# Start-up of the ScalarE stream: an early Silu activation, the shared scratch tile and the first row statistics and weight sums

A Trainium2 kernel in raw Bass, reviewed for correctness before it was run.

## The reference

~~~python
import numpy as np
import jax
import jax.numpy as jnp
def _softmax(x, axis=-1):
    return jax.nn.softmax(x, axis=axis)
def _gelu(x):
    return jax.nn.gelu(x, approximate=True)
def _silu(x):
    return jax.nn.silu(x)
def _sigmoid(x):
    return jax.nn.sigmoid(x)
def _layernorm(x, axis=-1, eps=1e-05):
    m = jnp.mean(x, axis=axis, keepdims=True)
    v = jnp.var(x, axis=axis, keepdims=True)
    return (x - m) / jnp.sqrt(v + eps)
def _scatter_add(tgt, idx, src, axis=0):
    return tgt.at[idx].add(src)
def _segment_sum(src, seg, n):
    return jax.ops.segment_sum(src, seg, n)
kernel_name = 'mk_prb_d1_jaxref_r4_40b166'
def setup_inputs(seed: int=0):
    np.random.seed(seed)
    _w = jnp.asarray
    def _L0_attn_setup():
        import jax, jax.numpy as jnp
        import numpy as np
        import math
        FACTOR = 1
        key = jax.random.key(seed)
        x = jax.random.normal(key, (8, 128, 1024), dtype=jnp.float32)
        return {'x': x}
    _L0_attn_in = _L0_attn_setup()
    def _L0_ffn_setup():
        import jax, jax.numpy as jnp
        import numpy as np
        _TRIPLES = [(1, 2, 3), (1, 4, 5), (1, 7, 6), (2, 4, 6), (2, 5, 7), (3, 4, 7), (3, 6, 5)]
        def _oct_struct():
            S = np.zeros((8, 8, 8), np.float32)
            S[0, 0, 0] = 1.0
            for i in range(1, 8):
                S[0, i, i] = 1.0
                S[i, 0, i] = 1.0
                S[i, i, 0] = -1.0
            for a, b, c in _TRIPLES:
                for x, y, z in ((a, b, c), (b, c, a), (c, a, b)):
                    S[x, y, z] = 1.0
                    S[y, x, z] = -1.0
            return jnp.asarray(S)
        S_OCT = _oct_struct()
        N_EMBD = 1024
        HIDDEN = 2732
        def ternary_dequant(W):
            scale = jnp.mean(jnp.abs(W))
            Wq = scale * jnp.clip(jnp.round(W / scale), -1.0, 1.0)
            return W + jax.lax.stop_gradient(Wq - W)
        def oct_ternary_linear(xp, W):
            Wq = ternary_dequant(W)
            M = jnp.einsum('jik,jod->koid', S_OCT, Wq)
            return jnp.einsum('...id,koid->...ko', xp, M)
        key = jax.random.key(seed)
        k1, k2, k3, k4 = jax.random.split(key, 4)
        B, T = (2, 512)
        d8, h8 = (N_EMBD // 8, HIDDEN // 8)
        std_in = 1.0 / np.sqrt(N_EMBD)
        std_h = 1.0 / np.sqrt(HIDDEN)
        return {'x': jax.random.normal(k1, (B, T, N_EMBD), jnp.float32), 'w_gate': jax.random.normal(k2, (8, h8, d8), jnp.float32) * std_in, 'w_up': jax.random.normal(k3, (8, h8, d8), jnp.float32) * std_in, 'w_down': jax.random.normal(k4, (8, d8, h8), jnp.float32) * std_h}
    _L0_ffn_in = _L0_ffn_setup()
    _d = {'L0_attn_x': _L0_attn_in['x'], 'L0_ffn_w_gate': _L0_ffn_in['w_gate'], 'L0_ffn_w_up': _L0_ffn_in['w_up'], 'L0_ffn_w_down': _L0_ffn_in['w_down']}
    _x0 = _d['L0_attn_x']
    _d['L0_attn_x'] = jax.random.normal(jax.random.fold_in(jax.random.key(seed), 1), (1, 2048, 1024), dtype=_x0.dtype)
    del _x0
    return _d
def reference(L0_attn_x, L0_ffn_w_gate, L0_ffn_w_up, L0_ffn_w_down):
    def _L0_attn_ref(x):
        import jax, jax.numpy as jnp
        import numpy as np
        import math
        FACTOR = 1
        B, C, L = x.shape
        xh = x[:, None]
        f = jnp.fft.rfft(xh, axis=-1)
        corr = jnp.fft.irfft(f * jnp.conj(f), n=L, axis=-1)
        top_k = int(FACTOR * math.log(L))
        weights, delay = jax.lax.top_k(corr, top_k)
        tmp_corr = jax.nn.softmax(weights, axis=-1)
        init_index = jnp.arange(L)
        idx = (init_index[None, None, None, None, :] + delay[..., None]) % L
        pattern = jnp.take_along_axis(xh[:, :, :, None, :], idx, axis=-1)
        delays_agg = jnp.sum(pattern * tmp_corr[..., None], axis=-2)
        return delays_agg[:, 0]
    def _L0_ffn_ref(x, w_gate, w_up, w_down):
        import jax, jax.numpy as jnp
        import numpy as np
        _TRIPLES = [(1, 2, 3), (1, 4, 5), (1, 7, 6), (2, 4, 6), (2, 5, 7), (3, 4, 7), (3, 6, 5)]
        def _oct_struct():
            S = np.zeros((8, 8, 8), np.float32)
            S[0, 0, 0] = 1.0
            for i in range(1, 8):
                S[0, i, i] = 1.0
                S[i, 0, i] = 1.0
                S[i, i, 0] = -1.0
            for a, b, c in _TRIPLES:
                for x, y, z in ((a, b, c), (b, c, a), (c, a, b)):
                    S[x, y, z] = 1.0
                    S[y, x, z] = -1.0
            return jnp.asarray(S)
        S_OCT = _oct_struct()
        N_EMBD = 1024
        HIDDEN = 2732
        def ternary_dequant(W):
            scale = jnp.mean(jnp.abs(W))
            Wq = scale * jnp.clip(jnp.round(W / scale), -1.0, 1.0)
            return W + jax.lax.stop_gradient(Wq - W)
        def oct_ternary_linear(xp, W):
            Wq = ternary_dequant(W)
            M = jnp.einsum('jik,jod->koid', S_OCT, Wq)
            return jnp.einsum('...id,koid->...ko', xp, M)
        B, T, D = x.shape
        xp = x.reshape(B, T, 8, D // 8)
        gate = oct_ternary_linear(xp, w_gate).reshape(B, T, -1)
        up = oct_ternary_linear(xp, w_up).reshape(B, T, -1)
        h = jax.nn.silu(gate) * up
        hp = h.reshape(B, T, 8, h.shape[-1] // 8)
        out = oct_ternary_linear(hp, w_down).reshape(B, T, D)
        return out
    x = L0_attn_x
    xn = _layernorm(x, axis=-1)
    x = x + _L0_attn_ref(xn) + _L0_ffn_ref(xn, L0_ffn_w_gate, L0_ffn_w_up, L0_ffn_w_down)
    return x
_drawn_inputs = setup_inputs
def setup_inputs(seed=0):
    import zlib
    import numpy as np
    out = dict(_drawn_inputs(seed))
    spreads = {}
    factors = {}
    for name, (base, spread) in spreads.items():
        noise = np.random.default_rng([zlib.crc32(name.encode()), seed]).standard_normal(out[name].shape)
        drawn = base * np.exp(spread * noise) if base else spread * noise
        out[name] = jnp.asarray(drawn.astype(out[name].dtype))
    for name, factor in factors.items():
        out[name] = (out[name] * factor).astype(out[name].dtype)
    return out
~~~

## The kernel before

This version failed with a data race:

~~~text
RaceCondition: Single-core race (core 0)
WRITE(junk) without proper synchronization with prior op WRITE(junk) which is Activation instruction #5, but this WRITE is only synchronized with Activation instructions through #0.
Prior Instruction I-6959 : ACT Activation wait:S[zeroed]>=1 out=[dt.float16@junk_set:[[1024, 128], [1, 1]]] in=[dt.float32@few_set:[[24, 128], [1, 1]], 0, 1, 0] func=ActivationFunctionType.Silu 
Current Instruction I-6961 : ACT Activation wait:S[x_in0]>=16 out=[dt.float16@junk_set:[[1024, 128], [1, 1024]], dt.float32@sm_set:[[16, 128], [1, 1]]] in=[dt.float32@xr_set:[[2048, 128], [1, 1024]], 0, 1, 0] func=ActivationFunctionType.Copy  update:S[sum_done]++1
~~~

Parts that the change does not touch are left out, as marked.

~~~python
def octonion_ffn_attention_kernel(nc, x, w_gate, w_up, w_down, dft, lag, out):
    import concourse.bass as bass
    from concourse import mybir
    from contextlib import ExitStack
    F32, F16, I32 = mybir.dt.float32, mybir.dt.float16, mybir.dt.int32
    ALU, ACT, AX = mybir.AluOpType, mybir.ActivationFunctionType, mybir.AxisListType
    P = 128
    ROWS, D = x.shape
    NJ, HB, DB = w_gate.shape
    NC = 3
    CH = -(-HB // NC)
    WIDE = tuple(len(range(c, HB, NC)) for c in range(NC))
    T = 256
    NT = T // P
    G = ROWS // T
    NTILE = ROWS // P
    N_W = NJ * HB * DB
    EPS = 1e-5
    XS = 512.0
    HS = 2.0 ** -7
    POWER = 1.0 / 4096.0
    MARGIN = 112.0
    LAG_SCALE = 16.0
    NL = lag.shape[2]
    NQ = dft.shape[1]
    TOP = 6
    STEPS = 35
    UP_SPECTRAL = (((0, 0, 10), (0, 11, 12), (1, 1, 13), (1, 10, 11), (2, 4, 8), (2, 15, 14), (3, 5, 15), (3, 14, 9)),
                   ((0, 6, 12), (0, 7, 8), (1, 12, 13), (1, 13, 9), (2, 2, 14), (2, 3, 10), (3, 8, 15), (3, 9, 11)))
    UP_TERMS = (((0, 18, 1), (0, 19, 5), (1, 20, 3), (1, 23, 6), (2, 16, 2), (2, 21, 4), (3, 17, 7), (3, 22, 0)),
                ((0, 19, 1), (0, 20, 6), (1, 18, 4), (1, 23, 2), (2, 21, 0), (2, 22, 5), (3, 16, 7), (3, 17, 3)))
    DOWN_SPECTRAL = (((0, 2, 9), (0, 9, 13), (1, 3, 12), (1, 8, 8), (2, 6, 11), (2, 13, 15), (3, 7, 14), (3, 12, 10)),
                     ((0, 0, 15), (0, 11, 8), (1, 1, 9), (1, 10, 14), (2, 4, 13), (2, 15, 10), (3, 5, 11), (3, 14, 12)))
    DOWN_TERMS = (((0, 20, 2), (0, 23, 7), (1, 16, 1), (1, 17, 5), (2, 18, 3), (2, 21, 4), (3, 19, 6), (3, 22, 0)),
                  ((0, 21, 2), (0, 24, 4), (1, 19, 0), (1, 20, 7), (2, 22, 5), (2, 23, 1), (3, 18, 6), (3, 25, 3)))
    UP_EIGHTS = ((16, 0, 1, 1), (17, 1, 3, -1), (20, 4, 2, 1), (22, 6, 2, -1))
    DOWN_EIGHTS = ((16, 0, 4, 1), (20, 4, 2, -1), (22, 6, 2, 1), (24, 0, 2, -1))
    NS, NSD = 24, 26
    units = [("T", 0, 0), ("S", 0), ("X", 0, 0), ("X", 0, 1), ("T", 1, 0), ("S", 1)]
    units += [("G", 0, 0, 0), ("G", 0, 0, 1), ("U", 0, 0, 0), ("U", 0, 0, 1), ("T", 0, 1), ("T", 1, 1), ("F", 0)]
    units += [("G", 0, 1, 0), ("U", 0, 1, 0), ("G", 0, 1, 1), ("U", 0, 1, 1), ("T", 0, 2), ("T", 1, 2)]
    units += [("X", 1, 0), ("S", 2), ("X", 1, 1)]
    units += [("G", 0, 2, 0), ("U", 0, 2, 0), ("G", 0, 2, 1), ("U", 0, 2, 1), ("F", 1), ("T", 2, 0), ("T", 2, 1), ("T", 2, 2)]
    for g in range(1, G):
        for c in range(NC):
            units += [("G", g, c, 0), ("U", g, c, 0), ("G", g, c, 1), ("U", g, c, 1)]
            if c < 2:
                units += [("N", g - 1, c)]
                if g < G - 1:
                    units += [("X", g + 1, c)]
            elif g < G - 1:
                units += [("F", g + 1)]
        if g == G - 1:
            units += [("R",)]
    units += [("-", i) for i in range(4)] + [("N", G - 1, 0), ("N", G - 1, 1)]
    N = len(units)
    place = {u: n for n, u in enumerate(units)}
    def rank(kinds):
        return {u: i for i, u in enumerate(u for u in units if u[0] in kinds)}
    prod_no = rank("GUN")
    quad_no = rank("GUNX")
    x_no, f_no, t_no, s_no = rank("X"), rank("F"), rank("T"), rank("S")
    g_no, u_no, n_no = rank("G"), rank("U"), rank("N")
    LAST = len(u_no) - 1
    halves, free_after = {}, {}
    spare = [(i, None) for i in range(8)]
    for u in units:
        if u[0] == "G" and u[3] == 0:
            two = sorted(spare[:2])
            spare = spare[2:]
            halves[u[1:3]] = tuple(i for i, _ in two)
            free_after[u[1:3]] = [n for _, n in two if n]
        if u[0] == "N":
            spare += [(halves[u[1], c][u[2]], u) for c in range(NC)]
    sum_at, var_at, rstd_at, norm_at, dot_at = {}, {}, {}, {}, {}
    for g in range(2, G):
        a, b = g - 2, g - 1
        sum_at[place["U", a, 2, 0]], sum_at[place["G", a, 2, 1]] = (g, 0), (g, 1)
        var_at[place["U", a, 2, 1]], var_at[place["F", b]] = (g, 0), (g, 1)
        rstd_at[u_no["U", a, 2, 1]] = g
        norm_at[place["G", b, 0, 1]], norm_at[place["U", b, 0, 1]] = (g, 0), (g, 1)
        dot_at[place["N", b - 1, 0]], dot_at[place["X", g, 0]] = (g, 0), (g, 1)
    dot_at[place["T", 1, 0]], dot_at[place["S", 1]] = (0, 0), (0, 1)
    sum_at[place["U", 0, 0, 1]], sum_at[place["T", 0, 1]] = (1, 0), (1, 1)
    var_at[place["T", 1, 1]], var_at[place["F", 0]] = (1, 0), (1, 1)
    rstd_at[2] = 1
    norm_at[place["U", 0, 1, 1]], norm_at[place["T", 0, 2]] = (1, 0), (1, 1)
    dot_at[place["X", 1, 0]], dot_at[place["S", 2]] = (1, 0), (1, 1)
    bound_at = place["N", G - 2, 1]
    ctx = ExitStack()
    with ctx:
        def sb(name, shape, dt):
            return ctx.enter_context(nc.sbuf_tensor(name, shape, dt))
        def sem(name):
            return ctx.enter_context(nc.semaphore(name))
        wg = sb("wg", [P, NC, NS, P], F16)
        wu = sb("wu", [P, NC, NS, P], F16)
        wd = sb("wd", [CH, NSD, NC, DB], F16)
        xop = sb("xop", [P, 2, 2 * NJ, 2, T], F16)
        hop = sb("hop", [P, 8, 2 * NJ, 2, P], F16)
        hx = sb("hx", [P, 4, 4, T], F32)
        hs = sb("hs", [CH, 8, T], F32)
        pk = sb("pk", [P, 2, 2, T], F32)
        bd = sb("bd", [P, 2, 2, T], F32)
        xr = sb("xr", [P, NT, D], F32)
        zx = sb("zx", [P, NT, D], F32)
        junk = sb("junk", [P, D], F16)
        dj = sb("dj", [P, D // 2], F16)
        fold1 = sb("fold1", [P, T], F16)
        pw = sb("pw", [P, NQ, T], F16)
        dft_sb = sb("dft_sb", [P, NQ, NQ * P], F16)
        lag_sb = sb("lag_sb", [P, NQ, NL], F16)
        ident = sb("ident", [P, P], F32)
        ones = sb("ones", [P, P], F32)
        few = sb("few", [P, 24], F32)
        asum = few[:, 0:6].rearrange("p (m i) -> p m i", i=2)
        tot, thr = few[:, 6:9], few[:, 9:12]
        gsc, ngsc, hsc, nhsc, osc, nosc, fs = [few[:, i:i + 1] for i in range(12, 19)]
        sm = sb("sm", [P, NTILE], F32)
        nm = sb("nm", [P, NTILE], F32)
        vr = sb("vr", [P, NTILE], F32)
        r0 = sb("r0", [P, NT], F32)
        rr = sb("rr", [P, NT], F32)
        rs = sb("rs", [P, NTILE], F32)
        nmrs = sb("nmrs", [P, NTILE], F32)
        onep = sb("onep", [P, NTILE], F32)
        mh = sb("mh", [P, NT], F32)
        dmin = sb("dmin", [P, NTILE], F32)
        dots = sb("dots", [P, NTILE], F32)
        hb = sm
        flag = sb("flag", [P, 1], I32)
        raw = hop[:, :, :, :, :].rearrange("p a f l t -> p (a f l t)").bitcast(F32)
        stage = [raw[:, 7168:7168 + NJ * NC * DB], raw[:, 10240:10240 + NJ * NC * DB], raw[:, 13312:13312 + NJ * HB]]
        up_stage = [stage[m].rearrange("p (j c d) -> p j c d", j=NJ, c=NC) for m in range(2)]
        down_stage = stage[2].rearrange("p (j h) -> p j h", j=NJ)
        small = zx[:, :, :].rearrange("p t d -> p (t d)").bitcast(F16)
        wt = [small[:, 1024 * i:1024 * (i + 1)].rearrange("p (j d) -> p j d", j=NJ) for i in range(2)]
        tt = [small[:, 2048 + 1024 * i:3072 + 1024 * i].rearrange("p (k v d) -> p k v d", k=4, v=2) for i in range(2)]
        abs_junk = hx[:, :, :, :].rearrange("p a i t -> p (a i t)").bitcast(F16)
        slow = raw
        slow_x = slow[:, 0:D]
        slow_out = slow[:, D:2 * D]
        slow_corr = slow[:, 2 * D:3 * D]
        slow_w = slow[:, 3 * D:4 * D]
        slow_xx = slow[:, 4 * D:6 * D]
        slow_acc = slow[:, 6 * D:7 * D]
        slow_junk = slow[:, 7 * D:8 * D]
        slow_mask = slow[:, 8 * D:9 * D]
        slow_top = slow[:, 9 * D:9 * D + 8]
        slow_neg = slow[:, 9 * D + 8:9 * D + 9]
        slow_st = slow[:, 9 * D + 16:9 * D + 32]
        acc = ctx.enter_context(nc.psum_tensor("acc", [P, 4, 2, 512], F32))
        def bank_pair(n, rows=P):
            return acc[0:rows, n % 4, :, :]
        x_in = [sem(f"x_in{t}") for t in range(NT)]; zx_in = [sem(f"zx_in{t}") for t in range(NT)]
        w_in = [sem(f"w_in{m}") for m in range(3)]; tab_in = sem("tab_in"); out_st = sem("out_st")
        const_done = sem("const_done"); pchain = sem("pchain"); zeroed = sem("zeroed"); row_zero = sem("row_zero"); padded = sem("padded")
        abs_done = [sem(f"abs_done{m}") for m in range(3)]
        total_mm = sem("total_mm"); total_read = sem("total_read"); thr_done = [sem(f"thr_done{m}") for m in range(3)]
        wt_mm = sem("wt_mm"); sign_done = sem("sign_done"); tern_done = sem("tern_done"); pairs_done = sem("pairs_done")
        slots_done = sem("slots_done"); eights_done = sem("eights_done"); scales_done = sem("scales_done")
        x_mm = sem("x_mm"); spec_mm = sem("spec_mm"); term_mm = sem("term_mm"); dft_mm = sem("dft_mm"); lag_mm = sem("lag_mm"); flag_mm = sem("flag_mm")
        copied = sem("copied"); l1_done = sem("l1_done"); y_done = sem("y_done")
        xhi_done = sem("xhi_done"); xhs_done = sem("xhs_done"); xlo_done = sem("xlo_done"); x_ready = sem("x_ready"); fold_done = sem("fold_done")
        silu_done = sem("silu_done"); h_done = sem("h_done"); hhi_done = sem("hhi_done"); h_free = sem("h_free")
        hpair_done = sem("hpair_done"); hs_done = sem("hs_done"); hhs_done = sem("hhs_done"); h_ready = sem("h_ready")
        sum_done = sem("sum_done"); mean_done = sem("mean_done"); var_done = sem("var_done");
        newton = sem("newton"); ln_done = sem("ln_done"); norm_done = sem("norm_done"); dot_done = sem("dot_done")
        power_done = sem("power_done"); bound_done = sem("bound_done"); z_done = sem("z_done"); tail_pair = sem("tail_pair"); tail_sum = sem("tail_sum"); tail_ready = sem("tail_ready"); out_done = sem("out_done")
        chain = sem("chain"); flag_sum = sem("flag_sum"); flag_done = sem("flag_done"); dve_tick = sem("dve_tick")
        s_sem = {n: sem("slow_" + n) for n in ("x_in", "ex_in", "dve", "act", "st", "ob")}
        s_lag = sem("slow_lag"); s_add = sem("slow_add")
        x_rows = x.rearrange("(n p) d -> n p d", p=P)
        out_rows = out.rearrange("(n p) d -> n p d", p=P)
        block = ctx.enter_context(nc.Block())
        def half_of(c_halves, first, level):
            a, b = c_halves
            return hop[0:CH, a:b + 1:b - a, first:first + 4, level, :]
        def by_tile(a):
            return a.rearrange("p i (b t) -> p b i t", t=P)
        @block.sync
        def _(sp):
            for t in range(NT):
                sp.dma_start(xr[:, t, :], x_rows[t, :, :]).then_inc(x_in[t], 16)
            for lo, hi in ((0, 96), (96, 112), (112, 113)):
                if lo == 96:
                    sp.wait_ge(row_zero, 2)
                sp.dma_start(stage[1][lo:hi, :].rearrange("p (j e) -> p j e", j=NJ),
                             w_up[:, NC * lo:NC * hi, :].rearrange("j (p c) d -> p j (c d)", c=NC)).then_inc(w_in[1], 16)
            sp.dma_start(stage[1][113:114, :].rearrange("p (j e) -> p j e", j=NJ)[:, :, 0:2 * DB],
                         w_up[:, NC * 113:HB, :].rearrange("j (p c) d -> p j (c d)", c=2)).then_inc(w_in[1], 16)
            sp.dma_start(down_stage, w_down.rearrange("j o h -> o j h")).then_inc(w_in[2], 16)
            sp.dma_start(dft_sb[:, :, :], dft).then_inc(tab_in, 16)
            sp.dma_start(lag_sb[:, :, :], lag).then_inc(tab_in, 16)
            def load_x(g):
                sp.wait_ge(x_mm, x_no["X", g - 1, 1] + 1)
                sp.wait_ge(dot_done, NT * g)
                for t in range(NT):
                    sp.dma_start(xr[:, t, :], x_rows[NT * g + t, :, :]).then_inc(x_in[t], 16)
            load_x(1)
            load_x(2)
            sp.wait_ge(slots_done, len(t_no))
            sp.wait_ge(eights_done, len(t_no))
            for t in range(NT):
                sp.dma_start(zx[:, t, :], x_rows[t, :, :]).then_inc(zx_in[t], 16)
            for g in range(G):
                for t in range(NT):
                    k = NT * g + t
                    sp.wait_ge(out_done, k + 1)
                    sp.dma_start(out_rows[k, :, :], zx[:, t, :]).then_inc(out_st, 16)
                    if g < G - 1:
                        sp.wait_ge(out_st, 16 * (k + 1))
                        sp.dma_start(zx[:, t, :], x_rows[k + NT, :, :]).then_inc(zx_in[t], 16)
                    if t == 0 and g + 3 < G:
                        load_x(g + 3)
            sp.wait_ge(out_st, 16 * NTILE)
            sp.nop()
        @block.tensor
        def _(pe):
            pe.wait_ge(const_done, 2)
            def bank_free(u):
                kind = u[0]
                if kind == "G":
                    pe.wait_ge(silu_done, g_no[u] + 1)
                elif kind == "U":
                    pe.wait_ge(h_done, u_no[u] + 1)
                elif kind == "N":
                    pe.wait_ge(out_done, n_no[u] + 1)
                elif kind == "X":
                    pe.wait_ge(x_ready, x_no[u] + 1)
                elif kind == "F":
                    pe.wait_ge(bound_done, f_no[u] + 1)
                elif kind == "T":
                    pe.wait_ge(tern_done, 2 * t_no[u] + 2)
                elif kind == "S":
                    pe.wait_ge(total_read, s_no[u] + 1)
                elif kind == "R":
                    pe.wait_ge(flag_done, 1)
            def gate_up(n, u, which):
                kind, g, c, Y = u
                wm = wg if kind == "G" else wu
                first = True
                if which == 0:
                    seen = set()
                    for i, (s, slot, form) in enumerate(UP_SPECTRAL[Y]):
                        for level in range(2):
                            last = nc.tensor.matmul(acc[:, n % 4, s // 2, T * (s % 2):T * (s % 2 + 1)], wm[:, c, slot, :],
                                                    xop[:, g % 2, form, level, :], start=s // 2 not in seen, stop=i % 4 == 3 and level == 1)
                            seen.add(s // 2)
                    last.then_inc(spec_mm, 1)
                else:
                    for i, (s, slot, form) in enumerate(UP_TERMS[Y]):
                        for level in range(2):
                            last = nc.tensor.matmul(acc[:, n % 4, s // 2, T * (s % 2):T * (s % 2 + 1)], wm[:, c, slot, :],
                                                    xop[:, g % 2, form, level, :], start=False, stop=i % 4 == 3 and level == 1, skip_group_check=True)
                    last.then_inc(term_mm, 1)
            def down(n, u, which):
                _, g, t = u
                table = DOWN_SPECTRAL if which == 0 else DOWN_TERMS
                seen = set()
                for c in range(NC):
                    if which == 0:
                        pe.wait_ge(h_ready, min(u_no["U", g, c, 1] + 1, LAST))
                        if u_no["U", g, c, 1] == LAST:
                            pe.wait_ge(tail_ready, 1)
                    for Y in range(2):
                        for i, (s, slot, form) in enumerate(table[Y]):
                            for level in range(2):
                                last = nc.tensor.matmul(acc[:, n % 4, Y, P * s:P * (s + 1)], hop[0:WIDE[c], halves[g, c][t], form, level, :],
                                                        wd[0:WIDE[c], slot, c, :], start=which == 0 and Y not in seen,
                                                        stop=c == NC - 1 and i == 7 and level == 1, skip_group_check=which == 1)
                                seen.add(Y)
                last.then_inc(spec_mm if which == 0 else term_mm, 1)
            for n in range(N + 2):
                if n < N:
                    u = units[n]
                    kind = u[0]
                    if n >= 4:
                        bank_free(units[n - 4])
                    if kind in "GU":
                        if u[3] == 0 and u[1] == 0:
                            pe.wait_ge(slots_done, t_no["T", "GU".index(kind), u[2]] + 1)
                            pe.wait_ge(eights_done, t_no["T", "GU".index(kind), u[2]] + 1)
                        if u == ("G", 0, 0, 0):
                            pe.wait_ge(padded, 2)
                        if kind == "G" and u[2:] == (0, 0):
                            pe.wait_ge(x_ready, 2 * u[1] + 2)
                        gate_up(n, u, 0)
                    elif kind == "N":
                        if u == ("N", 0, 0):
                            pe.wait_ge(slots_done, len(t_no))
                            pe.wait_ge(eights_done, len(t_no))
                        down(n, u, 0)
                    elif kind == "X":
                        pe.wait_ge(norm_done, NT * u[1] + NT)
                        for i in range(4):
                            for t in range(NT):
                                j = 2 * i + u[2]
                                last = nc.tensor.transpose(acc[:, n % 4, i // 2, T * (i % 2) + P * t:T * (i % 2) + P * (t + 1)],
                                                           xr[:, t, DB * j:DB * (j + 1)], ident[:, :])
                        last.then_inc(x_mm, 1)
                    elif kind == "F":
                        if u[1] == 0:
                            pe.wait_ge(tab_in, 32)
                        pe.wait_ge(fold_done, u[1] + 1)
                        pe.wait_ge(xhs_done, x_no["X", u[1], 0] + 1)
                        for m in range(NQ):
                            for q in range(NQ):
                                fold = xop[:, u[1] % 2, 9, 0, :] if q == 0 else fold1[:, :]
                                last = nc.tensor.matmul(acc[:, n % 4, 0, T * m:T * (m + 1)], dft_sb[:, q, P * m:P * (m + 1)], fold,
                                                        start=m == 0 and q == 0, stop=m == NQ - 1 and q == NQ - 1)
                        last.then_inc(dft_mm, 1)
                    elif kind == "T":
                        _, m, c = u
                        if c == 0:
                            pe.wait_ge(w_in[m], 64 if m < 2 else 16)
                        for j in range(NJ):
                            if m < 2:
                                src, rows, cols = up_stage[m][0:WIDE[c], j, c, :], P, WIDE[c]
                            else:
                                src, rows, cols = down_stage[:, j, c:c + NC * (WIDE[c] - 1) + 1:NC], WIDE[c], DB
                            last = nc.tensor.transpose(acc[0:rows, n % 4, j // 4, P * (j % 4):P * (j % 4) + cols], src,
                                                       ident[0:src.shape[0], 0:src.shape[0]])
                        last.then_inc(wt_mm, 1)
                    elif kind == "S":
                        pe.wait_ge(abs_done[u[1]], 2 if u[1] == 0 else 1)
                        nc.tensor.matmul(acc[:, n % 4, 0, 0:2], ones[:, :], asum[:, u[1], :], start=True, stop=True).then_inc(total_mm, 1)
                    elif kind == "R":
                        pe.wait_ge(flag_sum, 1)
                        nc.tensor.matmul(acc[:, n % 4, 0, 0:1], ones[:, :], fs[:, :], start=True, stop=True).then_inc(flag_mm, 1)
                if n >= 2:
                    u = units[n - 2]
                    if u[0] in "GU":
                        pe.wait_ge(y_done, 4 * quad_no[u] + 4)
                        gate_up(n - 2, u, 1)
                    elif u[0] == "N":
                        pe.wait_ge(y_done, 4 * quad_no[u] + 4)
                        down(n - 2, u, 1)
                    elif u[0] == "F":
                        pe.wait_ge(power_done, f_no[u] + 1)
                        for t in range(NT):
                            for m in range(NQ):
                                last = nc.tensor.matmul(acc[:, (n - 2) % 4, 1, NL * t:NL * (t + 1)], pw[:, m, P * t:P * (t + 1)], lag_sb[:, m, :],
                                                        start=t == 0 and m == 0, stop=t == NT - 1 and m == NQ - 1)
                        last.then_inc(lag_mm, 1)
        @block.scalar
        def _(act):
            for lo, hi in ((0, 96), (96, 112), (112, 113)):
                if lo == 96:
                    act.wait_ge(row_zero, 1)
                act.dma_start(stage[0][lo:hi, :].rearrange("p (j e) -> p j e", j=NJ),
                              w_gate[:, NC * lo:NC * hi, :].rearrange("j (p c) d -> p j (c d)", c=NC)).then_inc(w_in[0], 16)
            act.dma_start(stage[0][113:114, :].rearrange("p (j e) -> p j e", j=NJ)[:, :, 0:2 * DB],
                          w_gate[:, NC * 113:HB, :].rearrange("j (p c) d -> p j (c d)", c=2)).then_inc(w_in[0], 16)
            act.wait_ge(zeroed, 1)
            nc.scalar.activation(junk[:, 0:1], asum[:, 0, 0:1], ACT.Silu)
            def row_sum(g, t):
                k = NT * g + t
                act.wait_ge(x_in[t], 16 * (g + 1))
                if k:
                    act.wait_ge(sum_done, k)
                if g:
                    act.wait_ge(var_done, NT * g)
                nc.scalar.activation(junk[:, :], xr[:, t, :], ACT.Copy, accum_out=sm[:, k:k + 1]).then_inc(sum_done, 1)
                if t == NT - 1:
                    act.wait_ge(sum_done, k + 1)
                    nc.scalar.activation(nm[:, NT * g:NT * g + NT], sm[:, NT * g:NT * g + NT], ACT.Copy, scale=-1.0 / D).then_inc(mean_done, 1)
            def row_var(g, t):
                k = NT * g + t
                act.wait_ge(mean_done, g + 1)
                act.wait_ge(sum_done, NT * g + NT)
                if k:
                    act.wait_ge(var_done, k)
                nc.scalar.activation(junk[:, :], xr[:, t, :], ACT.Square, bias=nm[:, k:k + 1], accum_out=vr[:, k:k + 1]).then_inc(var_done, 1)
            def normalise(g, t):
                k = NT * g + t
                act.wait_ge(ln_done, g + 1)
                nc.scalar.activation(xr[:, t, :], xr[:, t, :], ACT.Identity, bias=nmrs[:, k:k + 1], scale=rs[:, k:k + 1]).then_inc(norm_done, 1)
            def absolute(m):
                act.wait_ge(w_in[m], 64 if m < 2 else 16)
                act.wait_ge(zeroed, 1)
                whole = NJ * NC * DB
                if m == 0:
                    nc.scalar.activation(abs_junk[0:CH, whole // 2:whole], stage[0][0:CH, whole // 2:whole], ACT.Abs, accum_out=asum[0:CH, 0, 1:2]).then_inc(abs_done[0], 1)
                elif m == 1:
                    act.wait_ge(abs_done[0], 2)
                    nc.scalar.activation(abs_junk[0:CH, 0:whole], stage[1][0:CH, :], ACT.Abs, accum_out=asum[0:CH, 1, 0:1]).then_inc(abs_done[1], 1)
                else:
                    act.wait_ge(abs_done[1], 1)
                    nc.scalar.activation(abs_junk[:, 0:NJ * HB], stage[2], ACT.Abs, accum_out=asum[:, 2, 0:1]).then_inc(abs_done[2], 1)
            def signs(n, u):
                _, m, c = u
                k = t_no[u]
                rows, cols = (P, WIDE[c]) if m < 2 else (WIDE[c], DB)
                act.wait_ge(wt_mm, k + 1)
                act.wait_ge(thr_done[m], 1)
                if k >= 2:
                    act.wait_ge(pairs_done, k - 1)
                    act.wait_ge(eights_done, k - 1)
                for b in range(2):
                    nc.scalar.activation(wt[k % 2][0:rows, 4 * b:4 * b + 4, 0:cols],
                                         acc[0:rows, n % 4, b, :].rearrange("p (j d) -> p j d", j=4)[:, :, 0:cols],
                                         ACT.Sign, bias=thr[0:rows, m:m + 1]).then_inc(sign_done, 1)
            def eights(u):
                _, m, c = u
                k = t_no[u]
                act.wait_ge(tern_done, 2 * k + 2)
                for slot, j, count, sign in UP_EIGHTS if m < 2 else DOWN_EIGHTS:
                    if m < 2:
                        dst = (wg, wu)[m][:, c, slot:slot + count, 0:WIDE[c]]
                        src = wt[k % 2][:, j:j + count, 0:WIDE[c]]
                    else:
                        dst = wd[0:WIDE[c], slot:slot + count, c, :]
                        src = wt[k % 2][0:WIDE[c], j:j + count, :]
                    last = nc.scalar.activation(dst, src, ACT.Copy, scale=8.0 * sign)
                last.then_inc(eights_done, 1)
            for n in range(N + 8):
                if 3 <= n < N + 3 and units[n - 3][0] == "U":
                    u = units[n - 3]
                    _, g, c, Y = u
                    m = u_no[u]
                    act.wait_ge(h_done, m + 1)
                    for v in free_after[g, c]:
                        act.wait_ge(term_mm, prod_no[v] + 1)
                    nc.scalar.activation(half_of(halves[g, c], 4 * Y, 0), by_tile(hx[0:CH, m % 4, :, :]), ACT.Copy).then_inc(hhi_done, 1)
                if n >= 6 and n - 6 < N and units[n - 6][0] == "U":
                    u = units[n - 6]
                    _, g, c, Y = u
                    m = u_no[u]
                    if m < LAST:
                        act.wait_ge(hs_done, 2 * m + 2)
                        sums = hs[:, 0:4, :]
                    else:
                        act.wait_ge(tail_sum, 1)
                        sums = pk[0:CH, :, :, :].rearrange("p a b t -> p (a b) t")
                    nc.scalar.activation(half_of(halves[g, c], NJ + 4 * Y, 0), by_tile(sums), ACT.Copy).then_inc(hhs_done, 1)
                if n < N:
                    u = units[n]
                    kind = u[0]
                    if u == ("T", 0, 0):
                        row_sum(0, 0)
                        row_sum(0, 1)
                        row_var(0, 0)
                        row_var(0, 1)
                        absolute(0)
                        normalise(0, 0)
                    if kind in "GUNX":
                        q = quad_no[u]
                        if q >= 2:
                            act.wait_ge(l1_done, 4 * q - 4)
                        pair = bank_pair(n)
                        if kind == "X":
                            act.wait_ge(x_mm, x_no[u] + 1)
                            nc.scalar.activation(pk[:, q % 2, :, :], pair[:, :, T:2 * T], ACT.Copy, scale=XS).then_inc(copied, 1)
                            nc.scalar.activation(xop[:, u[1] % 2, 4 * u[2]:4 * u[2] + 4, 0, :], pair.rearrange("p b (i t) -> p (b i) t", t=T),
                                                 ACT.Copy, scale=XS).then_inc(xhi_done, 1)
                        else:
                            act.wait_ge(spec_mm, prod_no[u] + 1)
                            if kind == "N":
                                nc.scalar.activation(pk[:, q % 2, :, :].rearrange("p y (i t) -> p y i t", t=P),
                                                     pair.rearrange("p y (s t) -> p y s t", t=P)[:, :, 1::2, :], ACT.Copy).then_inc(copied, 1)
                            else:
                                nc.scalar.activation(pk[0:CH, q % 2, :, :], pair[0:CH, :, T:2 * T], ACT.Copy).then_inc(copied, 1)
                    if kind == "F":
                        act.wait_ge(dft_mm, f_no[u] + 1)
                        nc.scalar.activation(pw[:, :, :].rearrange("p m t -> p (m t)"), acc[:, n % 4, 0, :], ACT.Square, scale=POWER).then_inc(power_done, 1)
                    if u == ("T", 1, 0):
                        absolute(1)
                    if u == ("G", 0, 0, 0):
                        absolute(2)
                if 2 <= n < N + 2 and units[n - 2][0] == "G":
                    u = units[n - 2]
                    m = g_no[u]
                    pair = bank_pair(n - 2, CH)
                    act.wait_ge(term_mm, prod_no[u] + 1)
                    if m >= 4:
                        act.wait_ge(h_free, m - 3)
                    if m == 0:
                        act.wait_ge(scales_done, 1)
                        act.wait_ge(abs_done[2], 1)
                    four = pair.rearrange("p b (i t) -> p (b i) t", t=T)
                    if u[3] == 0:
                        nc.scalar.activation(hx[0:CH, m % 4, 0:3, :], four[:, 0:3, :], ACT.Silu, scale=gsc[0:CH, :])
                        nc.scalar.activation(hx[0:CH, m % 4, 3, :], four[:, 3, :], ACT.Silu, scale=ngsc[0:CH, :]).then_inc(silu_done, 1)
                    else:
                        nc.scalar.activation(hx[0:CH, m % 4, :, :], four, ACT.Silu, scale=gsc[0:CH, :]).then_inc(silu_done, 1)
                if 1 <= n <= N:
                    u = units[n - 1]
# ... lines 489 to 521 left out
        def _(dve):
            count = [0]
            def link(ins):
                count[0] += 1
                ins.then_inc(chain, 1)
                dve.wait_ge(chain, count[0])
            nc.vector.memset(asum[:, :, :], 0.0).then_inc(zeroed, 1)
            for wm in (wg, wu):
                nc.vector.memset(wm[:, :, :, WIDE[2]:P], 0.0).then_inc(padded, 1)
            dve.wait_ge(padded, 2)
            dve.wait_ge(zeroed, 1)
            def thresholds(n, m):
                dve.wait_ge(total_mm, m + 1)
# ... lines 535 to 685 left out
            for n in range(N + 2):
# ... lines 687 to 693 left out
                if u == ("T", 0, 0):
                    dve.wait_ge(w_in[0], 64)
                    half = NJ * NC * DB // 2
                    nc.vector.tensor_reduce(asum[0:CH, 0, 0:1], stage[0][0:CH, 0:half], AX.X, ALU.add, apply_absolute_value=True).then_inc(abs_done[0], 1)
                    dve.wait_ge(ln_done, 1)
                    nc.vector.tensor_scalar(xr[:, 1, :], xr[:, 1, :], nm[:, 1:2], rs[:, 1:2], ALU.add, ALU.mult).then_inc(norm_done, 1)
# ... lines 700 to 804 left out
        def _(pool):
            for m in range(2):
                nc.gpsimd.memset(up_stage[m][96:CH, :, 2, :], 0.0).then_inc(row_zero, 1)
                pool.wait_ge(row_zero, m + 1)
            nc.gpsimd.memset(ident[:, :], 0.0).then_inc(pchain, 1)
            nc.gpsimd.memset(ones[:, :], 1.0).then_inc(const_done, 1)
            pool.wait_ge(pchain, 1)
            nc.gpsimd.affine_select(out=ident[:, :], in_=ident[:, :], compare_op=ALU.not_equal, fill=1.0, base=0,
                                    pattern=[[-1, P]], channel_multiplier=1).then_inc(const_done, 1)
            nc.gpsimd.memset(mh[:, :], -0.5).then_inc(pchain, 1)
            pool.wait_ge(pchain, 2)
            def rstd(g):
                two = slice(NT * g, NT * g + NT)
# ... lines 818 to 857 left out
def kernel(L0_attn_x, L0_ffn_w_gate, L0_ffn_w_up, L0_ffn_w_down):
# ... lines 859 to 862 left out
    L, P = 1024, 128
# ... lines 864 to 881 left out
    args = [nc.dram_tensor(n, a.shape, _mybir.dt.from_np(a.dtype), kind="ExternalInput").ap() for n, a in arrays.items()]
    out = nc.dram_tensor("out_y", (2048, L), _mybir.dt.float32, kind="ExternalOutput").ap()
# ... lines 884 to 887 left out
~~~

## The change

The kernel computes layernorm, autocorrelation attention and an octonion ternary FFN with hand-placed semaphores. A one-column Silu is issued on ScalarE while the first loads are in flight, so that the activation table is brought in early; it takes the zeroed `asum` column as input and drops its result in `junk`. This version gives that activation a semaphore, `table_in`, and makes ScalarE wait for it, so that the row sums which also use `junk` as scratch start after the Silu has finished.

~~~diff
--- before.py
+++ after.py
@@ -153,9 +153,9 @@
         def bank_pair(n, rows=P):
             return acc[0:rows, n % 4, :, :]
         x_in = [sem(f"x_in{t}") for t in range(NT)]; zx_in = [sem(f"zx_in{t}") for t in range(NT)]
         w_in = [sem(f"w_in{m}") for m in range(3)]; tab_in = sem("tab_in"); out_st = sem("out_st")
-        const_done = sem("const_done"); pchain = sem("pchain"); zeroed = sem("zeroed"); row_zero = sem("row_zero"); padded = sem("padded")
+        const_done = sem("const_done"); pchain = sem("pchain"); zeroed = sem("zeroed"); row_zero = sem("row_zero"); padded = sem("padded"); table_in = sem("table_in")
         abs_done = [sem(f"abs_done{m}") for m in range(3)]
         total_mm = sem("total_mm"); total_read = sem("total_read"); thr_done = [sem(f"thr_done{m}") for m in range(3)]
         wt_mm = sem("wt_mm"); sign_done = sem("sign_done"); tern_done = sem("tern_done"); pairs_done = sem("pairs_done")
         slots_done = sem("slots_done"); eights_done = sem("eights_done"); scales_done = sem("scales_done")
@@ -352,9 +352,10 @@
                               w_gate[:, NC * lo:NC * hi, :].rearrange("j (p c) d -> p j (c d)", c=NC)).then_inc(w_in[0], 16)
             act.dma_start(stage[0][113:114, :].rearrange("p (j e) -> p j e", j=NJ)[:, :, 0:2 * DB],
                           w_gate[:, NC * 113:HB, :].rearrange("j (p c) d -> p j (c d)", c=2)).then_inc(w_in[0], 16)
             act.wait_ge(zeroed, 1)
-            nc.scalar.activation(junk[:, 0:1], asum[:, 0, 0:1], ACT.Silu)
+            nc.scalar.activation(junk[:, 0:1], asum[:, 0, 0:1], ACT.Silu).then_inc(table_in, 1)
+            act.wait_ge(table_in, 1)
             def row_sum(g, t):
                 k = NT * g + t
                 act.wait_ge(x_in[t], 16 * (g + 1))
                 if k:
~~~

## The check

The check is the build for the chip, then a run in the instruction-level simulator with its race detector on. The run must end, and the outputs must be finite and agree with the reference within bounds. The ways it can end:

A. it passes
B. a data race: two accesses to the same memory (SBUF, PSUM or DRAM) that nothing orders, a PSUM bank conflict among them
C. a semaphore race: a wait that different increments can meet, or an increment or clear that is not ordered with a wait and can change what the wait sees
D. deadlock or hang: instructions wait on each other for ever, whether the build finds the cycle, the simulator stops, or the run times out
E. NaN or inf turns up in an output or on the way
F. wrong values: finite, but they differ from the reference by more than the check allows
G. a read of memory that was never written or still holds another tile's data, or an access out of bounds
H. the build refuses the kernel: no space, an operand or instruction that the hardware rules do not allow, or a check of the builder such as low-precision accumulation
I. the chip stops the program with an error

## The review, before the run

**The reported race.** The Silu writes `junk[:, 0:1]`, and `row_sum(0, 0)` then writes all of `junk` with only an `x_in[0]` wait. The Silu now carries `.then_inc(table_in, 1)`, and `act.wait_ge(table_in, 1)` stands before any other activation. There is one increment, one wait for 1 and no loop, so the count is right. ScalarE waits only for an instruction already in its own stream, so no new cycle appears. This pair is closed.

**Later writers of `junk`.**
- `row_sum(0, 1)` waits `sum_done >= 1`.
- `row_var(g, t)` waits `sum_done >= NT*g + NT`, and `var_done >= k` when k > 0.
- `row_sum` of a later group waits `var_done >= NT*g`.

Every write to `junk` in the shown code follows a wait on the write before it.

**The other operand of the Silu (least trust).** It reads `asum[:, 0, 0:1]`, which is column 0 of `few`. Its earlier writer is the DVE memset, ordered by `act.wait_ge(zeroed, 1)`.

The next writer is on DVE at unit ("T", 0, 0), which is n = 0: `nc.vector.tensor_reduce(asum[0:CH, 0, 0:1], ...)`. It writes the same column on partitions 0 to 113. The wait in front of it is `dve.wait_ge(w_in[0], 64)`.

- Those 64 counts come from four DMAs that ScalarE issues before the Silu. Their completion shows that the DMAs landed, and that ScalarE got as far as issuing them. It says nothing about the Silu that follows.
- The shown DVE waits before this point are `padded` and `zeroed`, both DVE's own increments.
- `dve.wait_ge(ln_done, 1)`, which would bring in ScalarE's row statistics through Pool, comes after the reduce.
- `table_in` is waited on only by ScalarE.

The Trainium skill's architecture overview says that engines are independent and ordered only through semaphores. The Silu's read and the DVE write are therefore unordered: a write-after-read pair on 114 partitions of one column. In practice the Silu very likely finishes long before the gate weights land, but a detector that follows semaphores does not accept timing. The earlier report came from the first `x_in[0]` arrival, so that run probably stopped before this pair was reached.

Two things could close it. One is a ScalarE wait in the omitted DVE lines before this branch, but n = 0 is the first unit, and the `dot_at`, `norm_at`, `sum_at` and `var_at` tables place nothing there. The other is a detector that ignores reads followed by writes.

**Neighbouring places.**
- `absolute(0)` accumulates into `asum[0:CH, 0, 1:2]`, a different column from both the Silu's and DVE's. Unit ("S", 0) waits `abs_done[0] >= 2`, one count from each engine.
- `abs_junk` needs 3072 fp16 columns and `hx` offers 8192. Its reuse is chained by `abs_done`, and the first real Silu waits `abs_done[2]`.
- Weight padding: ScalarE waits `row_zero >= 1` and SP waits `row_zero >= 2` before the DMAs over rows 96 and up. Row 113 receives 2 of its 3 chunks and the third stays zero. Four DMAs of 16 give the 64 waited for.
- In-place normalise of `xr` follows `ln_done`, which should follow both `var_done` counts; Pool's `rstd` body is not shown.
- PSUM banks rotate by `n % 4`, each freed by `bank_free(units[n - 4])`; the change does not touch them.
- Numerics: the Silu result is discarded, so no value changes. Its input is zeroed on all 128 partitions, so it reads nothing unwritten.
- Build: the change adds one semaphore and no memory. The earlier version already built and reached the simulator.

**Chances.** A 0.22, B 0.70, C 0.02, D 0.01, E 0.01, F 0.02, G 0.01, H 0.01, I 0.00.

Forecast: B.

## The result

The version failed with a data race.

~~~text
RaceCondition: Single-core race (core 0)
WRITE(few) without proper synchronization with prior op READ(few) which is Activation instruction #5, but this WRITE is only synchronized with Activation instructions through #0.
Prior Instruction I-6959 : ACT Activation wait:S[zeroed]>=1 out=[dt.float16@junk_set:[[1024, 128], [1, 1]]] in=[dt.float32@few_set:[[24, 128], [1, 1]], 0, 1, 0] func=ActivationFunctionType.Silu  update:S[table_in]++1
Current Instruction I-8197 : DVE TensorReduce wait:S[w_in0]>=64 out=[dt.float32@few_set:[[24, 114], [1, 1]]] in=[dt.float32@hop_set+7168:[[16384, 114], [1, 1536]]] op=AluOpType.add axis=AxisListType.X apply_absolute_value=True  update:S[abs_done0]++1
~~~

## The repair

A later version passed the same check. Against the failing version:

~~~diff
--- before.py
+++ after.py
@@ -346,20 +346,20 @@
         @block.scalar
         def _(act):
             for lo, hi in ((0, 96), (96, 112), (112, 113)):
                 if lo == 96:
                     act.wait_ge(row_zero, 1)
                 act.dma_start(stage[0][lo:hi, :].rearrange("p (j e) -> p j e", j=NJ),
                               w_gate[:, NC * lo:NC * hi, :].rearrange("j (p c) d -> p j (c d)", c=NC)).then_inc(w_in[0], 16)
             act.dma_start(stage[0][113:114, :].rearrange("p (j e) -> p j e", j=NJ)[:, :, 0:2 * DB],
                           w_gate[:, NC * 113:HB, :].rearrange("j (p c) d -> p j (c d)", c=2)).then_inc(w_in[0], 16)
-            act.wait_ge(zeroed, 1)
-            nc.scalar.activation(junk[:, 0:1], asum[:, 0, 0:1], ACT.Silu).then_inc(table_in, 1)
+            act.wait_ge(const_done, 2)
+            nc.scalar.activation(junk[:, 0:1], ones[:, 0:1], ACT.Silu).then_inc(table_in, 1)
             act.wait_ge(table_in, 1)
             def row_sum(g, t):
                 k = NT * g + t
                 act.wait_ge(x_in[t], 16 * (g + 1))
                 if k:
                     act.wait_ge(sum_done, k)
                 if g:
                     act.wait_ge(var_done, NT * g)
                 nc.scalar.activation(junk[:, :], xr[:, t, :], ACT.Copy, accum_out=sm[:, k:k + 1]).then_inc(sum_done, 1)
~~~

## Why

**The fault.** The early Silu reads a location that another engine rewrites soon after, and nothing orders the read before the write.

The reader is `nc.scalar.activation(junk[:, 0:1], asum[:, 0, 0:1], ACT.Silu).then_inc(table_in, 1)`. `asum` is `few[:, 0:6]` rearranged, so `asum[:, 0, 0:1]` is column 0 of `few` on 128 partitions. The message shows this as `in=[dt.float32@few_set:[[24, 128], [1, 1]]`.

The writer is DVE's `nc.vector.tensor_reduce(asum[0:CH, 0, 0:1], ...)` in the `("T", 0, 0)` branch. With `HB` = 341 and `NC` = 3, `CH` is 114, so it writes the same column on 114 partitions. The message shows `out=[dt.float32@few_set:[[24, 114], [1, 1]]]`.

**Order of events.**
- ScalarE issues four gate-weight DMAs, each adding 16 to `w_in[0]`. It then waits for `zeroed`, and only then runs the Silu.
- DVE waits `dve.wait_ge(w_in[0], 64)`, which the four DMAs satisfy. ScalarE issues them before the Silu, so their completion says nothing of the Silu.
- The other DVE waits shown to run before the reduce, on `padded` and `zeroed`, are for DVE's own increments. `dve.wait_ge(ln_done, 1)` comes after the reduce.
- The tool states the result: the write "is only synchronized with Activation instructions through #0", while the read is Activation instruction #5.

The wait on `zeroed` orders the Silu after DVE's memset of the column. It gives no order between the Silu and the next write to that column.

**What the change under review did.** `table_in` and ScalarE's wait on it close the earlier `junk` pair, which is no longer reported. DVE never waits on `table_in`, so the `few` pair stayed open. The Silu's input and the reduce are the same in the earlier version, so this pair was already there. The earlier run reported the `junk` pair instead.

**The repair.** Two lines change, and they belong together.
- `ones[:, 0:1]` replaces `asum[:, 0, 0:1]` as the input. The Silu no longer touches `few`, so the conflicting pair is gone. `ones` is written once in the printed code, by Pool's memset, and PE only reads it, so no later writer appears.
- `act.wait_ge(const_done, 2)` replaces `act.wait_ge(zeroed, 1)`. The new input needs its producer finished. `const_done` gets one increment from the memset of `ones` and one from the `affine_select` on `ident`, so 2 covers the memset.

This removes the conflict; it does not silence the check. Dropping the `zeroed` wait at this place leaves `absolute` covered, because it has its own `act.wait_ge(zeroed, 1)`. The `table_in` increment and wait are unchanged; they order `junk` and have nothing to do with this race.

A DVE wait on `table_in` in front of the reduce would also order the pair (not run).

**Not settled.** The omitted lines of the DVE stream are not visible, but the message shows that none of them gave the missing order.

## On a chip

On the printed code, little or no harm is to be expected on a chip: the Silu's result goes only to `junk`, which no printed line reads, and the Silu does not write `few`, so a late read would change no sum. This rests on the code alone; no run on a chip is shown.

## The review in hindsight

The review forecast B and named the exact pair. The step that decided it was to look past the repaired output operand to "The other operand of the Silu" and search forward for the next writer of that column, not only backward to the memset.

It then asked what `w_in[0] >= 64` proves about ScalarE, and answered that it shows that "ScalarE got as far as issuing them" and "says nothing about the Silu that follows". The tool's "only synchronized with Activation instructions through #0" bears out the second point.

It also checked that `dve.wait_ge(ln_done, 1)` stands after the reduce, so that wait, which could have carried ScalarE's progress, came too late. It listed what could still close the pair, and the run ruled those out. It explained the earlier report by that run having probably stopped first, which fits what the two runs show.

## What to carry to other kernels

When a race report is answered with a semaphore, check every operand of the named instruction, inputs included, and for each find the next writer as well as the last one. A wait on a DMA's completion shows that its data landed; it says nothing of the instructions that follow in the issuing engine's stream, and it should not be taken as proof that compute instructions issued earlier in that stream have finished. A dummy instruction is best fed from a constant that nothing writes again, with a wait on that constant's producer.
